# A change to a kernel

A Trainium2 kernel in Tile. Each change is traced through the code before it is run; then its result is given, and at the end why.

## The inputs

From the reference program:

~~~python
kernel_name = 'mk_xattn_ffn_d1_seqx_r4_fa3e8d'
~~~

The reference program's inputs, by name, type and shape:

~~~text
x: float32 [8, 256, 512]
fside_S2_0: float32 [256]
ctx_2048: float32 [8, 256, 512]
L0_xattn_k: float32 [32, 512]
L0_ffn_gate_w: float32 [8, 512]
L0_ffn_shared_wg: float32 [704, 512]
L0_ffn_shared_wu: float32 [704, 512]
L0_ffn_shared_wd: float32 [512, 704]
L0_ffn_exp_wg: float32 [8, 352, 512]
L0_ffn_exp_wu: float32 [8, 352, 512]
L0_ffn_exp_wd: float32 [8, 512, 352]
~~~

## The kernel

This version passes the check below.

~~~python
from contextlib import ExitStack
import concourse.bass as bass
import concourse.tile as tile
from concourse import mybir
from concourse.masks import make_identity
from concourse._compat import with_exitstack
F32 = mybir.dt.float32
I32 = mybir.dt.int32
AF = mybir.ActivationFunctionType
ALU = mybir.AluOpType
AX = mybir.AxisListType
PE = mybir.EngineType.PE
P = 128
B, D, L = 8, 256, 512
NH = 8
H = D // NH
NT = 16
R = D // NT
NTOK = NT * P
NLB = L // P
NCHUNK = 4
TPC = NT // NCHUNK
TC = TPC * P
NEXP = 8
FF = 352
F_TILES = [(0, 128), (128, 128), (256, 96)]
SFF = 2 * FF
NSF = 6
LAST = SFF % P
NGU = 2 * NLB * FF
NWD = len(F_TILES) * L
Q = 32
NQ = P // Q
HALVES = 2 * NTOK // P
CPE = NTOK // P
SQUARES = (7, 8, 9, 11, 12, 13, 14)
NPURE, NMIX, NCOND = 26, NEXP, 16
NSURE, NHALF = NPURE + NMIX, NMIX + NCOND
NBLK = NPURE + NHALF
HP = P // 2
SIN, SOUT = (0, 0, 1, 1), (0, 1, 1, 0)
BIN, BOUT = (1, 3, 0, 2), (0, 2, 1, 3)
STRAIGHT, TURNED = (6, 7, 4, 5, 3, 2, 5, 4), (2, 3)
TZ = [(d, d - 1) for d in STRAIGHT] + [(d - 1, d) for d in TURNED] + [(1, 0), (0, 1)]
NTZ = len(TZ) * HP
TZ_AT = {(0, 3): 0, (1, 3): 2, (0, 1): 4, (1, 2): 4, (0, 2): 6, (2, 3): 8}
TZ_10, TZ_01 = 10, 11
H9 = 10
EPS = 1e-5
CTXBUFS, TZBUFS = 5, 3
WARM, FILL = 5, 3
SCALE = 2.5
@with_exitstack
def tile_xattn_moe(
    ctx: ExitStack,
    tc: tile.TileContext,
    x: bass.AP,
    xv: bass.AP,
    cT: bass.AP,
    toep: bass.AP,
    skip: bass.AP,
    gwT: bass.AP,
    sgu: bass.AP,
    sd: bass.AP,
    egu: bass.AP,
    ed: bass.AP,
    out: bass.AP,
):
    nc = tc.nc
    V, G, A, T, S = nc.vector, nc.gpsimd, nc.scalar, nc.tensor, nc.sync
    ctx.enter_context(tc.manual_schedule())
    PS = bass.MemoryType.PSUM
    def pool(name, bufs=1, stack=ctx, **kw):
        return stack.enter_context(tc.tile_pool(name=name, bufs=bufs, **kw))
    shared_scope, conv_scope, ps_scope = ExitStack(), ExitStack(), ExitStack()
    const = pool("const")
    small = pool("small", 2)
    dram = pool("dram", space=bass.MemoryType.DRAM)
    rows = pool("rows", 4)
    shp = pool("shp", stack=shared_scope)
    cvp = pool("cvp", 3, stack=conv_scope, side="right")
    ps_acc = pool("ps_acc", 3, stack=ps_scope, space=PS)
    ps_tp = pool("ps_tp", 2, stack=ps_scope, space=PS)
    x1, x2, ctxT, tzs = {}, {}, {}, {}
    def load_tile(t):
        if t < NT:
            x1[t] = cvp.tile([P, L], F32, tag="x1", name=f"x1_{t}")
            S.dma_start(out=x1[t], in_=xv[t])
            ctxT[t] = cvp.tile([P, NLB + 2, B, R], F32, tag="ctx", name=f"ctxT_{t}", bufs=CTXBUFS)
            S.dma_start(out=ctxT[t], in_=cT[t])
    def load_residual(t):
        if 0 <= t < NT:
            x2[t] = shp.tile([P, L], F32, tag="x2", name=f"x2_{t}", bufs=9)
            S.dma_start(out=x2[t], in_=x[t])
    def load_toeplitz(h):
        if h < H:
            tzs[h] = cvp.tile([P, NTZ], F32, tag="tz", name=f"tz_{h}", bufs=TZBUFS)
            S.dma_start(out=tzs[h], in_=toep[h])
    load_tile(0)
    load_toeplitz(0)
    load_tile(1)
    load_toeplitz(1)
    ones = const.tile([P, P], F32, name="ones")
    G.memset(ones, 1.0)
    A.activation(const.tile([P, 1], F32, name="table_first"), ones[:, :1], AF.Sqrt)
    filler = rows.tile([P, 2 * P], F32, tag="xg", name="filler")
    G.memset(filler, 0.0)
    ident = const.tile([P, P], F32, name="ident")
    make_identity(nc, ident)
    skip_sb = const.tile([P, D], F32, name="skip_sb")
    S.dma_start(out=skip_sb, in_=skip.partition_broadcast(P))
    gw_sb = const.tile([P, NLB, 32], F32, name="gw_sb")
    G.memset(gw_sb, 0.0)
    S.dma_start(out=gw_sb[:, :, :NEXP], in_=gwT.rearrange("(k p) e -> p k e", p=P))
    load_tile(2)
    rank = const.tile([P, NEXP], F32, name="rank")
    base = const.tile([P, NEXP], F32, name="base")
    for e in range(NEXP):
        G.memset(rank[:, e : e + 1], float(NEXP - e))
        G.memset(base[:, e : e + 1], float(NTOK * e))
    upper = const.tile([P, P], F32, name="upper")
    G.memset(upper, 1.0)
    G.affine_select(
        out=upper,
        in_=upper,
        pattern=[[1, P]],
        compare_op=ALU.is_gt,
        fill=0.0,
        base=0,
        channel_multiplier=-1,
    )
    def iota(name, n, step, mult, base=0, dtype=F32):
        t = const.tile([P, n], dtype, name=name)
        G.iota(
            t,
            pattern=[[step, n]],
            base=base,
            channel_multiplier=mult,
            allow_small_or_imprecise_dtypes=True,
        )
        return t
    tokoff = iota("tokoff", NT, P, 1, base=-NTOK)
    lane = iota("lane", 1, 0, 1)
    place = const.tile([P, NEXP], F32, name="place")
    G.tensor_copy(place, base)
    xn_d = dram.tile([NTOK + P, L], F32, name="xn_d")
    xv_d = [dram.tile([P, L], F32, name=f"xv_d{t}") for t in range(NT)]
    cv_d = {t: dram.tile([P, L], F32, name=f"cv_d{t}") for t in SQUARES}
    NCOL = NEXP * CPE
    table = dram.tile([P * NCOL, 2], F32, name="table")
    zero = rows.tile([P, L], F32, tag="xg", name="zero")
    G.memset(zero, 0.0)
    S.dma_start(out=table.rearrange("(p c) f -> p (c f)", p=P), in_=zero[:, : 2 * NCOL])
    S.dma_start(out=xn_d[NTOK:, :], in_=zero)
    S.dma_start(out=out[NTOK:, :], in_=zero)
    entries = const.tile([P, NCHUNK, TPC, 2, 2], F32, name="entries")
    masks = []
    for n in range(2):
        G.tensor_copy(
            entries[:, :, :, n, 0], tokoff.rearrange("p (c i) -> p c i", c=NCHUNK)
        )
        masks.append(const.tile([P, 2 * TPC + 1, NEXP], F32, name=f"mask{n}"))
        G.memset(masks[n], 0.0)
    wsh = shp.tile([P, NLB, 2 * SFF], F32, name="wsh")
    wshd = shp.tile([P, NSF, L], F32, name="wshd")
    def load_shared():
        S.dma_start(out=wsh, in_=sgu)
        S.dma_start(
            out=wshd[:, : NSF - 1], in_=sd[: (NSF - 1) * P].rearrange("(t p) d -> p t d", p=P)
        )
        for half in range(2):
            S.dma_start(
                out=wshd[half * LAST : (half + 1) * LAST, NSF - 1], in_=sd[(NSF - 1) * P :]
            )
    def stats(mv, n, src):
        st = small.tile([P, V.BN_STATS_DIM], F32, tag="st", name=f"st{n}")
        V.bn_stats(st, src)
        V.bn_aggr(mv, st)
    eps = const.tile([P, 1], F32, name="eps")
    G.memset(eps, EPS)
    def root(n, var, scale):
        r = small.tile([P, 1], F32, tag="rstd", name=f"rstd{n}", bufs=3)
        A.activation(r, var, AF.Sqrt, scale=scale, bias=eps)
        return r
    def sums_of(src, scratch, n):
        mean = small.tile([P, 1], F32, tag="mean", name=f"mean{n}")
        var = small.tile([P, 1], F32, tag="var", name=f"var{n}")
        A.activation(scratch, src, AF.Identity, accum_out=mean)
        A.mul(mean, mean, -1.0 / L)
        A.activation(scratch, src, AF.Square, bias=mean, accum_out=var)
        return mean, var
    def bias_of(n, mean, r):
        nb = small.tile([P, 1], F32, tag="nb", name=f"nb{n}", bufs=3)
        A.mul(nb, mean, r)
        return r, nb
    def rstd_of(mv, n):
        r = root(n, mv[:, 1:2], 1.0)
        V.reciprocal(r, r)
        nb = small.tile([P, 1], F32, tag="nb", name=f"nb{n}", bufs=3)
        V.scalar_tensor_tensor(nb, mv[:, 0:1], -1.0, r, ALU.mult, ALU.mult)
        return r, nb
    def normed(xn, src, rb):
        A.activation(xn, src, AF.Identity, scale=rb[0], bias=rb[1])
    def transposed(dst, src, n):
        pt = ps_tp.tile([P, NLB, P], F32, tag="tp", name=f"pt{n}")
        for k in range(NLB):
            T.transpose(pt[:, k, :], src[:, k * P : (k + 1) * P], ident)
        A.copy(dst, pt)
    vT, convT, xfT, xn1, xn2 = {}, {}, {}, {}, {}
    def make_first_vT():
        vT[0] = cvp.tile([P, NLB, B, R], F32, tag="vT", name="vT_0")
        xn = xn1.pop(0)
        pt = ps_tp.tile([P, NLB, P], F32, tag="tp", name="ptv_0")
        for mb in range(NLB):
            k = BIN.index(mb)
            T.transpose(pt[:, k, :], xn[:, k * P : (k + 1) * P], ident)
        first = BIN.index(0)
        for at in slice(first, first + 1), slice(0, first), slice(first + 1, NLB):
            A.copy(vT[0][:, at].rearrange("p k b r -> p k (b r)"), pt[:, at])
    def make_vT(t):
        vT[t] = cvp.tile([P, NLB, B, R], F32, tag="vT", name=f"vT_{t}")
        transposed(vT[t].rearrange("p k b r -> p k (b r)"), xn1.pop(t), f"v_{t}")
    xq = {}
    def quarters(key, rows_d):
        xq[key] = cvp.tile([P, NQ, P], F32, tag="xq", name=f"xq_{key[0]}{key[1]}", bufs=3)
        for q in range(NQ):
            S.dma_start(
                out=xq[key][q * Q : (q + 1) * Q],
                in_=rows_d[:, q * P : (q + 1) * P].rearrange("(c b) m -> b c m", b=Q),
            )
    def squares_T(dst, key):
        V.transpose(
            dst.rearrange("p k (c b) -> p c k b", b=Q),
            xq.pop(key).rearrange("p c (k a) -> p c k a", a=Q),
        )
    ahead = {}
    def first_sums(t):
        if t >= NT:
            return
        xn1[t] = cvp.tile([P, NQ, NLB, Q], F32, tag="xn1", name=f"xn1_{t}", bufs=2)
        ahead[t] = sums_of(x1[t], xn1[t].rearrange("p s k a -> p (s k a)"), f"1_{t}")
    def first_root(t):
        mean, var = ahead[t]
        ahead[t] = mean, root(f"1_{t}", var, 1.0 / L)
    def first_norm(t):
        mean, r = ahead.pop(t)
        V.reciprocal(r, r)
        rb = bias_of(f"1_{t}", mean, r)
        xn = xn1.pop(t)
        normed(xn, x1.pop(t).rearrange("p (k s a) -> p s k a", s=NQ, a=Q), rb)
        A.dma_start(out=xv_d[t], in_=xn.rearrange("p s k a -> p (s k a)"))
    def square_vT(t):
        vT[t] = cvp.tile([P, NLB, B, R], F32, tag="vT", name=f"vT_{t}")
        squares_T(vT[t].rearrange("p k b r -> p k (b r)"), ("v", t))
    def second_norm(t, rb):
        xn = cvp.tile([P, L], F32, tag="xn2", name=f"xn2_{t}", bufs=2)
        normed(xn, x2[t], rb)
        A.dma_start(out=xn_d[t * P : (t + 1) * P, :], in_=xn)
        if t < NT - 1:
            return
        xn2[t] = cvp.tile([P, NLB, NQ, Q], F32, tag="xn1", name="xn2_kqa", bufs=2)
        A.copy(xn2[t], xn.rearrange("p (q k a) -> p k q a", q=NQ, a=Q))
    def xfT_of(t):
        c, i = divmod(t, TPC)
        if i == 0:
            xfT[c] = shp.tile([P, NLB, TPC, P], F32, tag="xfT", name=f"xfT_{c}", bufs=2)
        return xfT[c][:, :, i, :]
    def square_xfT(t):
        squares_T(xfT_of(t), ("f", t))
    def make_xfT(t):
        transposed(xfT_of(t), xn2.pop(t).rearrange("p k q a -> p (k q a)"), f"f_{t}")
    kvs, kss, boths = {}, {}, {}
    def head_cols(h):
        t, hh = divmod(h, 2)
        return t, slice(hh * NH, (hh + 1) * NH)
    def make_kv(h):
        if h >= H:
            return
        t, cols = head_cols(h)
        kv = cvp.tile([P, NLB, B, NH, NH], F32, tag="kv", name=f"kv_{h}")
        for mb in range(NLB):
            at = BIN.index(mb)
            G.tensor_tensor(
                kv[:, mb],
                vT[t][:, at, :, cols].unsqueeze(2).to_broadcast([P, B, NH, NH]),
                ctxT[t][:, at, :, cols].unsqueeze(3).to_broadcast([P, B, NH, NH]),
                ALU.mult,
            )
        kvs[h] = kv
        if h >= H9:
            ks = rows.tile([P, L], F32, tag="xg", name=f"ks_{h}")
            flat = kv.rearrange("p k b j i -> p k (b j i)")
            G.tensor_tensor(ks, flat[:, 0], flat[:, 1], ALU.add)
            td = cvp.tile([P, 2, P], F32, tag="td", name=f"td_{h}", bufs=2)
            tb = tzs[h][:, : 4 * P].rearrange("p (n m q) -> p n m q", n=2, m=2)
            G.tensor_tensor(td, tb[:, :, 0], tb[:, :, 1], ALU.subtract)
            kss[h] = ks, td
    def conv_products(h):
        kv, tz = kvs.pop(h).rearrange("p k b j i -> p k (b j i)"), tzs.pop(h)
        nine = h >= H9
        if nine:
            ks, td = kss.pop(h)
            same = ps_acc.tile([P, 2, L], F32, tag="acc", name=f"same_{h}")[:, 0]
        pss = {
            n: ps_acc.tile([P, 2, B, NH, NH], F32, tag="acc", name=f"cv_{h}_{n}")
            for n in ((1, 0) if nine else (0, 1))
        }
        places = [BOUT.index(lb) for lb in range(NLB)]
        banks = [pss[n // 2][:, n % 2].rearrange("p b j i -> p (b j i)") for n in places]
        half = slice(0, HP), slice(HP, P)
        whole = slice(0, P)
        total = [1, 2, 2, 3] if nine else [1, 2, 3, 4]
        left = [[n] * 2 for n in total]
        def product(lb, w, x, cols=whole):
            here = [n for n in range(2) if cols.start <= n * HP < cols.stop]
            first = left[lb][here[0]] == total[lb]
            for n in here:
                left[lb][n] -= 1
            T.matmul(
                banks[lb][cols],
                lhsT=w,
                rhs=x,
                start=first,
                stop=left[lb][here[0]] == 0,
            )
        def of(at, n=2, rows=whole):
            return tz[rows, at * HP : (at + n) * HP]
        def diagonal():
            for lb in range(NLB):
                product(lb, of(TZ_01 if SIN[lb] else TZ_10, 1), kv[:, lb], half[1 - SOUT[lb]])
            for lb in range(NLB):
                rows = half[SIN[lb]]
                at = TZ_10 if SIN[lb] else TZ_01
                product(lb, of(at, 1, rows), kv[rows, lb], half[SOUT[lb]])
        if h == 0:
            order = [(0, 1), (0, 2), (0, 3), (1, 2), (1, 3), None, (2, 3)]
        elif not nine:
            order = [None, (0, 2), (1, 2), (0, 1), (0, 3), (1, 3), (2, 3)]
        else:
            order = [(0, 1), (2, 3)]
            T.matmul(same, lhsT=of(TZ_AT[0, 2]), rhs=ks, start=True, stop=True)
            again, turned = [
                rows.tile([P, L], F32, tag="xg", name=f"{name}_{h}") for name in ("same", "turned")
            ]
            for n in range(2):
                A.copy(turned[half[n]], same[half[1 - n]])
            A.copy(again, same)
            boths[h] = {2: again, 3: turned}
        for pair in order:
            if pair is None:
                diagonal()
            else:
                mb, lb = pair
                product(lb, of(TZ_AT[pair]), kv[:, mb])
        if nine:
            product(3, td[:, 0], kv[:, 0])
            diagonal()
            product(2, td[:, 1], kv[:, 1])
        return pss
    def weigh(h, n, ps):
        t, cols = head_cols(h)
        if t not in convT:
            convT[t] = cvp.tile([P, NLB, B, R], F32, tag="conv", name=f"convT_{t}")
        for i, lb in enumerate(BOUT[2 * n : 2 * n + 2]):
            if lb in boths.get(h, ()):
                bank = ps[:, i].rearrange("p b j i -> p (b j i)")
                V.tensor_tensor(bank, bank, boths[h].pop(lb), ALU.add)
        prod = cvp.tile([P, 2 * B, NH, NH], F32, tag="prod", name=f"prod_{h}_{n}", bufs=1)
        two = slice(2 * n, 2 * n + 2)
        V.tensor_tensor(
            prod,
            ps.rearrange("p k b j i -> p (k b) j i"),
            ctxT[t][:, 2 + 2 * n : 4 + 2 * n, :, cols]
            .rearrange("p k b i -> p (k b) i")
            .unsqueeze(2)
            .to_broadcast([P, 2 * B, NH, NH]),
            ALU.mult,
        )
        V.tensor_reduce(
            convT[t][:, two, :, cols].rearrange("p k b j -> p (k b) j"), prod, AX.X, ALU.add
        )
    skips, sums = {}, {}
    BY_HEAD = "p k b (h i) -> p (k b h) i"
    def skip_products(t):
        if t >= NT:
            return
        s = cvp.tile([P, NLB, B, R], F32, tag="skip", name=f"skip_{t}")
        G.tensor_tensor(s, vT[t], ctxT[t][:, :NLB], ALU.mult)
        flat = s.rearrange("p k b r -> p (k b) r")
        G.tensor_tensor(
            flat,
            flat,
            skip_sb[:, t * R : (t + 1) * R].unsqueeze(1).to_broadcast([P, NLB * B, R]),
            ALU.mult,
        )
        skips[t] = s
    def skip_sum(t):
        if t >= NT:
            return
        n = 2 * B * 2
        sums[t] = small.tile([P, 3 * n], F32, tag="w", name=f"w_{t}")
        V.tensor_reduce(
            sums[t][:, : 2 * n], skips[t].rearrange(BY_HEAD, i=NH), AX.X, ALU.add
        )
    def skip_turn(t):
        if t >= NT:
            return
        n = 2 * B * 2
        for half in range(2):
            A.copy(
                sums[t][half * HP : (half + 1) * HP, 2 * n :],
                sums[t][(1 - half) * HP : (2 - half) * HP, :n],
            )
    def skip_spread(t):
        if t >= NT:
            return
        G.tensor_tensor(
            skips[t].rearrange(BY_HEAD, i=NH),
            ctxT[t][:, 2:].rearrange(BY_HEAD, i=NH),
            sums.pop(t)[:, 2 * B * 2 :].unsqueeze(2).to_broadcast([P, NLB * B * 2, NH]),
            ALU.mult,
        )
    def add_skip(t):
        V.tensor_tensor(convT[t], convT[t], skips.pop(t), ALU.add)
    res = {}
    def residual_T(t):
        pt = ps_tp.tile([P, NLB, P], F32, tag="tp", name=f"ptr_{t}")
        for k in range(NLB):
            T.transpose(pt[:, k, :], convT[t][:, k].rearrange("p b r -> p (b r)"), ident)
        res[t] = pt
    def residual_squares(t):
        rt = rows.tile([P, NQ, NLB, Q], F32, tag="xT", name=f"rt_{t}", bufs=3)
        V.transpose(
            rt,
            convT[t].rearrange("p k b r -> p k (b r)").rearrange("p k (j b) -> p j k b", b=Q),
        )
        S.dma_start(out=cv_d[t], in_=rt.rearrange("p j k a -> p (j k a)"))
        rd = rows.tile([P, NQ, NLB, Q], F32, tag="xT", name=f"rd_{t}", bufs=3)
        for j in range(NQ):
            S.dma_start(
                out=rd[j * Q : (j + 1) * Q].rearrange("p i k a -> p i (k a)"),
                in_=cv_d[t][:, j * P : (j + 1) * P].rearrange("(i b) m -> b i m", b=Q),
            )
        res[t] = rd.rearrange("p i k a -> p (i k a)")
    def add_residual(t):
        if t not in SQUARES:
            add_residual_T(t)
            return
        V.tensor_tensor(x2[t], x2[t], res.pop(t), ALU.add)
    def add_residual_T(t):
        ps = res.pop(t).rearrange("p k (i a) -> p k i a", a=Q)
        v = x2[t].rearrange("p (i k a) -> p k i a", i=NQ, a=Q)
        V.tensor_tensor(v, v, ps, ALU.add)
    lg, plT, picks = {}, {}, {}
    scatters = []
    def route_logits(c):
        pl = ps_tp.tile([P, TC], F32, tag="tp", name=f"pl_{c}")
        for k in range(NLB):
            T.matmul(
                pl[32 * k : 32 * (k + 1)],
                lhsT=gw_sb[:, k, :],
                rhs=xfT[c][:, k].rearrange("p i t -> p (i t)"),
                start=True,
                stop=True,
            )
        lg[c] = small.tile([P, TC], F32, tag="lg", name=f"lg_{c}")
        A.copy(lg[c], pl)
    def route_T(c):
        plT[c] = ps_tp.tile([P, TPC, P], F32, tag="tp", name=f"plT_{c}")
        for i in range(TPC):
            T.transpose(plT[c][:, i, :], lg[c][:, i * P : (i + 1) * P], ident)
    shape = [P, TPC, NEXP]
    def along(t):
        return t.unsqueeze(2).to_broadcast(shape)
    def route_scores(c):
        logit = small.tile(shape, F32, tag="logit", name=f"logit_{c}")
        V.tensor_reduce(
            logit,
            plT[c].rearrange("p i (k e) -> p i e k", k=NLB)[:, :, :NEXP, :],
            AX.X,
            ALU.add,
        )
        A.activation(plT[c][:, :, :NEXP], logit, AF.Sigmoid)
    def route_pick(c):
        def rt(name, s=shape, dtype=F32):
            return small.tile(s, dtype, tag=name, name=f"{name}_{c}")
        ps = plT.pop(c)
        def pt(n, m=NEXP):
            return ps[:, :, 32 * n : 32 * n + m]
        score, left, key = pt(0), pt(1), pt(2)
        best = rt("best", [P, TPC])
        top, sel = [], []
        for n in range(2):
            src = left if n else score
            top.append(rt(f"top{n}", [P, TPC]))
            sel.append(rt(f"sel{n}"))
            V.tensor_reduce(top[n], src, AX.X, ALU.max)
            V.tensor_tensor(key, src, along(top[n]), ALU.is_equal)
            V.tensor_tensor(key, key, rank.unsqueeze(1).to_broadcast(shape), ALU.mult)
            V.tensor_reduce(best, key, AX.X, ALU.max)
            V.tensor_tensor(sel[n], key, along(best), ALU.is_equal)
            if n == 0:
                V.scalar_tensor_tensor(left, sel[0], -2.0, score, ALU.mult, ALU.add)
        second, den = pt(3, 1)[:, :, 0], ps[:, :, 3 * 32 + 1]
        V.tensor_reduce(second, left, AX.X, ALU.max)
        V.tensor_tensor(den, top[0], second, ALU.add)
        V.tensor_scalar(den, den, 1e-20, 1.0 / SCALE, ALU.add, ALU.mult)
        V.reciprocal(den, den)
        entry = entries[:, c]
        for n in range(2):
            V.tensor_tensor(entry[:, :, n, 1], top[n], den, ALU.mult)
        mask = masks[c % 2]
        V.tensor_tensor(key, key, along(best), ALU.is_equal)
        V.tensor_tensor(mask[:, TPC : 2 * TPC], sel[0], key, ALU.add)
        picks[c] = (sel, entry, mask)
    ranks = {}
    def route_ranks(c):
        _, _, mask = picks[c]
        ps = ps_tp.tile([P, TPC + 1, NEXP], F32, tag="tp", name=f"rk_{c}")
        for n in range(TPC + 1):
            T.matmul(
                ps.rearrange("p i e -> p (i e)"),
                lhsT=ones if n else upper,
                rhs=mask[:, TPC - n : 2 * TPC + 1 - n].rearrange("p i e -> p (i e)"),
                start=(n == 0),
                stop=(n == TPC),
            )
        ranks[c] = ps
    def route_places(c):
        def rt(name, s=shape, dtype=F32):
            return small.tile(s, dtype, tag=name, name=f"{name}_{c}")
        sel, entry, _ = picks.pop(c)
        ps = ranks.pop(c)
        pos = ps[:, :TPC]
        V.tensor_tensor(pos, pos, place.unsqueeze(1).to_broadcast(shape), ALU.add)
        V.tensor_tensor(place, place, ps[:, TPC], ALU.add)
        for n in range(2):
            at, to = rt("at"), rt(f"to{n}", [P, TPC], I32)
            V.tensor_tensor(at, pos, sel[n], ALU.mult)
            with nc.allow_low_precision(reason="whole numbers below 2**14"):
                V.tensor_reduce(to, at, AX.X, ALU.add)
            for i in range(TPC):
                ins = G.indirect_dma_start(
                    out=table,
                    out_offset=bass.IndirectOffsetOnAxis(ap=to[:, i : i + 1], axis=0),
                    in_=entry[:, i, n, :],
                    in_offset=None,
                    bounds_check=P * NCOL - 1,
                    oob_is_err=True,
                )
                tc.declare_no_dep(ins.ins, group="table", reason="no two rows have one place")
                tc.add_to_no_dep_group("table", ins.ins)
                scatters.append(ins)
    hTs = {}
    owed = []
    def up_step(c, ft):
        if ft == 0:
            hTs[c] = shp.tile([P, NSF, TC], F32, tag="hT", name=f"hT_{c}")
        rhs = [xfT[c][:, k].rearrange("p i t -> p (i t)") for k in range(NLB)]
        pair = ps_acc.tile([P, 2, TC], F32, tag="acc", name=f"gu_{c}_{ft}")
        def product(n, m0, m):
            ps = pair[:, n]
            for k in range(NLB):
                T.matmul(
                    ps, lhsT=wsh[:, k, m0 : m0 + m], rhs=rhs[k], start=(k == 0), stop=(k == NLB - 1)
                )
            return ps
        if ft < NSF - 1:
            w = P
            g = product(0, ft * 2 * P, P)
            u = product(1, ft * 2 * P + P, P)
        else:
            w = LAST
            g = product(0, ft * 2 * P, 2 * w)
            u = g[w:]
        sg = shp.tile([P, TC], F32, tag="sg", name=f"sg_{c}_{ft}", bufs=2)
        A.activation(sg[:w], g[:w], AF.Sigmoid)
        def rest():
            V.tensor_tensor(sg[:w], sg[:w], g[:w], ALU.mult)
            if ft < NSF - 1:
                V.tensor_tensor(hTs[c][:, ft, :], sg, u, ALU.mult)
                return
            for half in range(2):
                V.tensor_tensor(
                    by_half(hTs[c][half * w : (half + 1) * w, ft], half),
                    by_half(sg[:w], half),
                    by_half(u, half),
                    ALU.mult,
                )
        owed.append(rest)
    def by_half(a, half):
        return a.rearrange("p (i h t) -> p i h t", h=2, t=P)[:, :, half]
    pair, both = [], []
    def down_step(c, i):
        t = c * TPC + i
        if i % 2 == 0:
            both.append(ps_acc.tile([P, 2, L], F32, tag="acc", name=f"dn_{t}"))
        ps = both[-1][:, i % 2]
        for ft in range(NSF - 1):
            T.matmul(
                ps,
                lhsT=hTs[c][:, ft, i * P : (i + 1) * P],
                rhs=wshd[:, ft, :],
                start=(ft == 0),
                stop=False,
            )
        pair.append((t, ps))
        if i % 2 == 0:
            return
        for half, (tt, pp) in enumerate(pair):
            at = slice(half * LAST, (half + 1) * LAST)
            j = tt - c * TPC
            T.matmul(
                pp,
                lhsT=hTs[c][at, NSF - 1, j * P : (j + 1) * P],
                rhs=wshd[at, NSF - 1, :],
                start=False,
                stop=True,
            )
        ready = pair[:]
        pair.clear()
        def rest():
            for tt, pp in ready:
                V.tensor_tensor(x2[tt], pp, x2[tt], ALU.add)
                S.dma_start(out=out[tt * P : (tt + 1) * P, :], in_=x2[tt])
        owed.append(rest)
    def down_steps(c, i, n):
        for j in range(i, i + n):
            down_step(c, j)
    steps = []
    for c in range(NCHUNK):
        steps += [(8 * c + 10, up_step, c, ft) for ft in range(NSF)]
        n = 2 if c < NCHUNK - 2 else 1
        steps += [(8 * c + 10, down_steps, c, i, n) for i in range(0, TPC, n)]
    def settle():
        while owed:
            owed.pop(0)()
    def g(name, s, dtype=F32):
        return const.tile(s, dtype, name=name)
    def block_experts():
        V.tensor_tensor(place, place, base, ALU.subtract)
        counts = small.tile([P, TC], F32, tag="lg", name="counts")
        full = counts[:, : NEXP * CPE].rearrange("p (e i) -> p e i", i=CPE)
        V.tensor_tensor(
            full,
            place.unsqueeze(2).to_broadcast([P, NEXP, CPE]),
            thresh.unsqueeze(1).to_broadcast([P, NEXP, CPE]),
            ALU.is_gt,
        )
        nblk = g("nblk", [P, NEXP])
        V.tensor_reduce(nblk, full, AX.X, ALU.add)
        V.tensor_scalar_max(nblk, nblk, 1.0)
        ends = g("ends", [P, 2 * NEXP])
        V.tensor_copy(ends[:, 0:1], nblk[:, 0:1])
        for e in range(1, NEXP):
            V.tensor_tensor(ends[:, e : e + 1], ends[:, e - 1 : e], nblk[:, e : e + 1], ALU.add)
        gap = g("gap", [P, NEXP])
        V.tensor_scalar(gap, nblk, -1.0, float(CPE), ALU.mult, ALU.add)
        V.memset(gap[:, NEXP - 1 :], 1000.0)
        full_k = [P, NPURE, NEXP]
        past = counts[:, : NEXP * NPURE].rearrange("p (k e) -> p k e", e=NEXP)
        V.tensor_tensor(
            past,
            blockno.unsqueeze(2).to_broadcast(full_k),
            ends[:, :NEXP].unsqueeze(1).to_broadcast(full_k),
            ALU.is_ge,
        )
        ek = g("ek", [P, NPURE], I32)
        with nc.allow_low_precision(reason="whole numbers below 8"):
            V.tensor_reduce(ek, past[:, :, : NEXP - 1], AX.X, ALU.add)
        V.tensor_tensor(past, past, gap.unsqueeze(1).to_broadcast(full_k), ALU.mult)
        col = g("col", [P, NPURE])
        V.tensor_reduce(col, past, AX.X, ALU.add)
        V.tensor_tensor(col, col, blockno, ALU.add)
        pick = g("pick", [P, NPURE])
        V.tensor_scalar(pick, col, lane, None, ALU.is_equal)
        return ek, pick, nblk, ends
    def half_experts(nblk, ends):
        odd = g("odd", [P, NEXP])
        V.scalar_tensor_tensor(odd, nblk, -float(P), place, ALU.mult, ALU.add)
        V.tensor_scalar(odd, odd, float(HP), None, ALU.is_gt)
        V.tensor_scalar(ends[:, :NEXP], ends[:, :NEXP], 2.0, None, ALU.mult)
        V.tensor_scalar(nblk, nblk, 2.0, None, ALU.mult)
        begin = g("begin", [P, 1])
        V.tensor_scalar_max(begin, ends[:, NEXP - 1 : NEXP], 2.0 * NPURE)
        for e in range(NEXP):
            at = NEXP + e
            V.tensor_tensor(
                ends[:, at : at + 1],
                ends[:, at - 1 : at] if e else begin,
                odd[:, e : e + 1],
                ALU.add,
            )
        skip_by = g("skip_by", [P, 2 * NEXP])
        most = NEXP - 1
        V.tensor_scalar(skip_by[:, :NEXP], nblk, -1.0, float(HALVES), ALU.mult, ALU.add)
        V.tensor_tensor(skip_by[:, NEXP:-1], skip_by[:, :most], nblk[:, 1:], ALU.add)
        V.tensor_tensor(skip_by[:, NEXP:-1], skip_by[:, NEXP:-1], odd[:, :most], ALU.subtract)
        turn = skip_by[:, most:NEXP]
        V.tensor_scalar(turn, turn, nblk[:, 0:1], ends[:, most:NEXP], ALU.add, ALU.add)
        V.tensor_scalar(turn, turn, begin, -float(HALVES * NEXP), ALU.subtract, ALU.add)
        V.memset(skip_by[:, -1:], 4096.0)
        segs = [P, NHALF, 2 * NEXP]
        past = small.tile([P, TC], F32, tag="lg", name="past_half")[:, : NHALF * 2 * NEXP]
        past = past.rearrange("p (i e) -> p i e", e=2 * NEXP)
        V.tensor_tensor(
            past,
            halfno.unsqueeze(2).to_broadcast(segs),
            ends.unsqueeze(1).to_broadcast(segs),
            ALU.is_ge,
        )
        V.tensor_tensor(past, past, skip_by.unsqueeze(1).to_broadcast(segs), ALU.mult)
        half = g("half", [P, NHALF])
        V.tensor_reduce(half, past, AX.X, ALU.add)
        V.tensor_tensor(half, half, halfno, ALU.add)
        experts = [P, NHALF, NEXP - 1]
        V.tensor_tensor(
            past[:, :, : NEXP - 1],
            half.unsqueeze(2).to_broadcast(experts),
            expert_thresh.unsqueeze(1).to_broadcast(experts),
            ALU.is_ge,
        )
        eh = g("eh", [P, NHALF], I32)
        with nc.allow_low_precision(reason="whole numbers below 8"):
            V.tensor_reduce(eh, past[:, :, : NEXP - 1], AX.X, ALU.add)
        any_half = g("any_half", [P, 2, NHALF])
        for n in range(2):
            V.tensor_scalar(any_half[:, n], half, float(-n), lane2, ALU.add, ALU.is_equal)
        first_half = g("first_half", [P, NEXP])
        V.tensor_scalar(first_half, first_block, lane, None, ALU.is_equal)
        used = g("used", [P, 1], I32)
        V.tensor_copy(used, ends[:, 2 * NEXP - 1 :])
        return eh, any_half, first_half, used
    def load_table():
        tab = const.tile([P, P, 2], F32, name="tab")
        second, first = slice(HP, P), slice(0, HP)
        by_block = table.rearrange("(k b) f -> k b f", b=P)
        most = P - 16
        for p0, p1, to, k0, half in (
            (0, P, first, 0, second),
            (0, most, second, 1, first),
            (most, P - 1, second, most + 1, first),
            (P - 1, P, second, 0, first),
        ):
            ins = S.dma_start(out=tab[p0:p1, to], in_=by_block[k0 : k0 + p1 - p0, half])
            for s in scatters:
                tc.add_manual_dep(
                    ins.ins,
                    s.ins.name,
                    mybir.DependencyInfo(
                        mybir.DependencyClass.Sync, mybir.DependencyReason.DATA
                    ),
                    reason="the table's rows come from all of them",
                )
        return tab
    row = g("row", [P, NBLK], I32)
    second_row = g("second_row", [HP, NMIX], I32)
    gate = g("gate", [P, NBLK])
    def lay_rows(to, ps, name, at=slice(0, P)):
        spare = g(name, [P, to.shape[1]])
        V.tensor_scalar(spare[at], ps, 0.0, lane[at], ALU.is_equal, ALU.mult)
        V.scalar_tensor_tensor(to, ps, float(NTOK), spare[at], ALU.add, ALU.add)
    def slots(tab, pick):
        ps = ps_tp.tile([P, 2, NPURE], F32, tag="tp", name="slots_ps")
        for f in range(2):
            T.matmul(ps[:, f, :], lhsT=tab[:, :, f], rhs=pick, start=True, stop=True)
        lay_rows(row[:, :NPURE], ps[:, 0, :], "spare")
        V.tensor_copy(gate[:, :NPURE], ps[:, 1, :])
    def half_slots(any_half, first_half):
        ps = ps_tp.tile([P, 3, NHALF], F32, tag="tp", name="halves_ps")
        halves = [slice(n * HP, (n + 1) * HP) for n in range(2)]
        for f in range(2):
            for n in range(2):
                T.matmul(
                    ps[halves[0], f],
                    lhsT=tab[:, halves[n], f],
                    rhs=any_half[:, n],
                    start=(n == 0),
                    stop=(n == 1),
                )
        for at, f, to in ((1, 0, 0), (1, 1, 1), (0, 0, 2)):
            T.matmul(
                ps[halves[at], to, :NMIX],
                lhsT=tab[:, halves[1], f],
                rhs=first_half,
                start=True,
                stop=True,
            )
        for n, m in enumerate((NHALF, NMIX)):
            at, cols = halves[n], slice(NPURE, NPURE + m)
            lay_rows(row[at, cols], ps[at, 0, :m], f"spare_{n}", at)
            V.tensor_copy(gate[at, cols], ps[at, 1, :m])
        lay_rows(second_row, ps[halves[0], 2, :NMIX], "spare_2", halves[0])
    def first_of_all(t):
        mv = small.tile([P, V.BN_AGGR_DIM], F32, tag="mv", name=f"mvp_{t}")
        stats(mv, f"p_{t}", x1[t])
        xn1[t] = cvp.tile([P, L], F32, tag="xn1", name=f"xn1_{t}", bufs=2)
        r = root(f"p_{t}", mv[:, 1:2], 1.0)
        V.reciprocal(r, r)
        V.tensor_scalar(xn1[t], x1.pop(t), mv[:, 0:1], r, ALU.subtract, ALU.mult)
    first_of_all(0)
    warm = ps_acc.tile([P, 2, L], F32, tag="acc", name="warm")[:, 0, : 2 * P]
    def fill(n):
        for _ in range(n):
            T.matmul(warm, lhsT=ones, rhs=filler, start=True, stop=True)
    fill(WARM)
    make_first_vT()
    fill(FILL)
    make_kv(0)
    first_of_all(1)
    make_kv(1)
    skip_products(0)
    lane2 = iota("lane2", 1, 0, 2)
    blockno = iota("blockno", NPURE, 1, 0)
    halfno = iota("halfno", NHALF, 1, 0, base=2 * NPURE)
    thresh = iota("thresh", CPE, P, 0, base=P)
    expert_thresh = iota("expert_thresh", NEXP - 1, HALVES, 0, base=HALVES)
    first_block = iota("first_block", NEXP, CPE, 0, base=-1)
    G.memset(first_block[:, 0:1], float(P - 1))
    todo = iter(steps)
    done = 0
    def step():
        nonlocal done
        _, f, *a = next(todo)
        f(*a)
        done += 1
    for h in range(H):
        t, odd = divmod(h, 2)
        load_toeplitz(h + 2)
        if not odd:
            load_tile(t + 3)
            load_residual(t - 1)
        elif t == NT - 1:
            load_residual(t)
        if h == 3:
            load_shared()
        if odd and t + 2 < NT:
            first_root(t + 2)
        c, r = divmod(h - 10, 8)
        if c >= 0 and r == 2:
            route_scores(c)
        settle()
        pss = conv_products(h)
        if h > 1 and not odd:
            skip_turn(t)
        if not odd:
            first_sums(t + 2)
        elif t + 2 < NT:
            first_norm(t + 2)
            quarters(("v", t + 2), xv_d[t + 2])
        nine, picks_here = h >= H9, c >= 0 and r == 2
        if not nine:
            weigh(h, 0, pss[0])
        if odd and t > 0:
            add_residual(t - 1)
            mv = small.tile([P, V.BN_AGGR_DIM], F32, tag="mv", name=f"mv_{h}")
            stats(mv, f"2_{t}", x2[t - 1])
            rt = root(f"2_{t}", mv[:, 1:2], 1.0)
            V.reciprocal(rt, rt)
            nb = small.tile([P, 1], F32, tag="nb", name=f"nb2_{t}", bufs=3)
            V.tensor_scalar(nb, mv[:, 0:1], rt, -1.0, ALU.mult, ALU.mult)
            second_norm(t - 1, (rt, nb))
            quarters(("f", t - 1), xn_d[(t - 1) * P : t * P, :])
        if not odd and t > 0:
            add_skip(t - 1)
            if t - 1 in SQUARES:
                residual_squares(t - 1)
            if t + 1 < NT:
                square_vT(t + 1)
            if t > 1 and not picks_here:
                square_xfT(t - 2)
        if picks_here:
            route_pick(c)
        if c >= 0 and r == 4:
            route_places(c)
        if nine:
            weigh(h, 1, pss[1])
            weigh(h, 0, pss[0])
            if picks_here:
                square_xfT(t - 2)
        else:
            weigh(h, 1, pss[1])
        if odd or h == 0:
            skip_sum(t + odd)
        if h == 0:
            skip_turn(0)
        if h == 0:
            make_vT(1)
        if h == 0:
            make_kv(2)
        if not odd:
            skip_spread(t)
        if h > 0:
            make_kv(h + 2)
        if not odd:
            skip_products(t + 1)
        while done < h - 9 + h // (H - 1) and steps[done][0] <= h:
            settle()
            step()
        if not odd and t > 0 and t - 1 not in SQUARES:
            residual_T(t - 1)
        if c >= 0:
            if r == 0:
                route_logits(c)
            if r == 1:
                route_T(c)
            if r == 3:
                route_ranks(c)
    last_t, last_c = NT - 1, NCHUNK - 1
    settle()
    add_skip(last_t)
    square_xfT(last_t - 1)
    step()
    residual_T(last_t)
    settle()
    add_residual(last_t)
    mv = small.tile([P, V.BN_AGGR_DIM], F32, tag="mv", name="mv_last")
    stats(mv, "2_last", x2[last_t])
    second_norm(last_t, rstd_of(mv, "_last"))
    step()
    make_xfT(last_t)
    conv_scope.close()
    wgu_pool = pool("wgu", side="right", reuse_waits="tile")
    wgu_sb = wgu_pool.tile([P, NEXP, NGU], F32, name="wgu_sb")
    for e in range(NEXP):
        S.dma_start(out=wgu_sb[:, e], in_=egu[e])
    step()
    assert done == len(steps) - NSF - TPC
    route_logits(last_c)
    settle()
    step()
    route_T(last_c)
    route_scores(last_c)
    route_pick(last_c)
    settle()
    step()
    route_ranks(last_c)
    route_places(last_c)
    ek, pick, nblk, ends = block_experts()
    eh, any_half, first_half, used = half_experts(nblk, ends)
    tab = load_table()
    settle()
    for n in range(3):
        step()
        settle()
    step()
    slots(tab, pick)
    half_slots(any_half, first_half)
    settle()
    xn_q = xn_d.rearrange("t (q l) -> (t q) l", q=NQ)
    xgs, xTs, eks = {}, {}, {}
    late = []
    def send_late():
        while late:
            send, *half = late.pop()
            send(*half)
    picked_ds = {}
    def rows_in(b):
        return P if b < NSURE else HP
    def gather(b):
        n = rows_in(b)
        own = rows if b < NSURE else spare
        picked = own.tile([P, L], F32, tag="picked", name=f"picked_{b}", bufs=2 if b < NSURE else 1)
        G.indirect_dma_start(
            out=picked[:n],
            out_offset=None,
            in_=xn_d,
            in_offset=bass.IndirectOffsetOnAxis(ap=row[:n, b : b + 1], axis=0),
            bounds_check=NTOK + P - 1,
            oob_is_err=True,
        )
        picked_d = dram.tile([n, L], F32, name=f"picked_d_{b}")
        S.dma_start(out=picked_d, in_=picked[:n])
        picked_ds[b] = picked_d
    def bring(b):
        n, picked_d = rows_in(b), picked_ds.pop(b)
        xgs[b] = (rows if b < NSURE else spare).tile([P, NQ, P], F32, tag="xg", name=f"xg_{b}")
        for q in range(NQ):
            S.dma_start(
                out=xgs[b][q * Q : (q + 1) * Q, : n // Q],
                in_=picked_d[:, q * P : (q + 1) * P].rearrange("(c b) m -> b c m", b=Q),
            )
    def load_ek(b):
        i = b - NPURE
        e = nc.values_load(
            ek[0:1, b : b + 1] if i < 0 else eh[0:1, i : i + 1], engines=[PE], min_val=0,
            max_val=NEXP - 1 if i >= 0 else min(b, NEXP - 1),
            skip_runtime_bounds_check_because="an expert is a count of at most seven",
        )
        eks[b] = [(slice(0, P if i < 0 else HP), e)]
        if 0 <= i < NMIX:
            eks[b].append((slice(HP, P), i))
    def weights(sb, b, e, at, n):
        most = NEXP if b >= NPURE else min(b + 1, NEXP)
        w = sb[:, :most].rearrange("p e f -> p (e f)")
        at = e * sb.shape[2] + at
        return w[:, at : at + n] if isinstance(e, int) else w[:, bass.ds(at, n)]
    def block_T(b):
        own = (rows, 3) if b < NSURE else (spare, 1)
        nq = rows_in(b) // Q
        xTs[b] = own[0].tile([P, NLB, NQ, Q], F32, tag="xT", name=f"xT_{b}", bufs=own[1])
        V.transpose(
            xTs[b][:, :, :nq].rearrange("p k c b -> p c k b"),
            xgs.pop(b)[:, :nq].rearrange("p c (k a) -> p c k a", a=Q),
        )
    AHEAD = 2
    FIRST = 7
    seq = list(range(NPURE))
    for i in range(NMIX):
        seq.insert(FIRST + i + i // 4 * 4, NPURE + i)
    for k in range(AHEAD + 3):
        gather(seq[k])
        if k:
            bring(seq[k - 1])
    for k in range(AHEAD):
        load_ek(seq[k])
    for k in range(TPC):
        step()
        settle()
        if k <= AHEAD:
            block_T(seq[k])
    ps_scope.close()
    shared_scope.close()
    wd_pool = pool("wd", reuse_waits="tile")
    wd_sb = wd_pool.tile([P, NEXP, NWD], F32, name="wd_sb")
    def load_wd(e):
        if e >= NEXP:
            return
        wde = wd_sb[:, e].rearrange("p (t d) -> p t d", d=L)
        S.dma_start(
            out=wde[:, 0:2, :], in_=ed[e, 0 : 2 * P].rearrange("(t p) d -> p t d", p=P)
        )
        S.dma_start(out=wde[: FF - 2 * P, 2, :], in_=ed[e, 2 * P : FF])
    for e in range(AHEAD):
        load_wd(e)
    blk = pool("blk", 3, reuse_waits="tile")
    ps_y = pool("ps_y", 2, space=PS, reuse_waits="tile")
    ps_b = pool("ps_b", 2, space=PS, reuse_waits="tile")
    spare = pool("spare", reuse_waits="tile")
    ps_spare = pool("ps_spare", space=PS, reuse_waits="tile")
    NF = len(F_TILES)
    hs, hTb = {}, {}
    def block_up(k, last):
        n = rows_in(k)
        ps = (ps_b if k < NSURE else ps_spare).tile([P, 2, L], F32, tag="up", name=f"up_{k}")
        for m in range(2):
            for j in range(NLB):
                for at, e in eks[k]:
                    T.matmul(
                        ps[at, m, :FF],
                        lhsT=xTs[k][:, j].rearrange("p c b -> p (c b)")[:, at],
                        rhs=weights(wgu_sb, k, e, (m * NLB + j) * FF, FF),
                        start=(j == 0),
                        stop=(j == NLB - 1),
                    )
        hk = (blk if k < NSURE else spare).tile([P, FF], F32, tag="h", name=f"h_{k}")
        A.activation(hk[:n], ps[:n, 0, :FF], AF.Sigmoid)
        V.tensor_tensor(hk[:n], hk[:n], ps[:n, 0, :FF], ALU.mult)
        xTs.pop(k)
        if not last:
            V.tensor_tensor(hk[:n], hk[:n], ps[:n, 1, :FF], ALU.mult)
            hs[k] = hk
            return
        hp = blk.tile([P, NF, NQ, Q], F32, tag="hp", name=f"hp_{k}", bufs=1)
        for q0, q1, n in ((0, NQ - 1, NF), (NQ - 1, NQ, NF - 1)):
            squares = slice(q0 * NF * Q, (q0 * NF + (q1 - q0) * n) * Q)
            V.tensor_tensor(
                hp[:, :n, q0:q1].rearrange("p t q a -> p q t a"),
                hk[:, squares].rearrange("p (q t a) -> p q t a", t=n, a=Q),
                ps[:, 1, squares].rearrange("p (q t a) -> p q t a", t=n, a=Q),
                ALU.mult,
            )
        hs[k] = hp
    def last_hT(k):
        hp = hs.pop(k).rearrange("p t q a -> p (t q a)")
        pt = ps_y.tile([P, NF, P], F32, tag="dn", name=f"hT_ps_{k}")
        hT = blk.tile([P, NF, NQ, Q], F32, tag="hT", name=f"hTb_{k}")
        for ft, (f0, fw) in enumerate(F_TILES):
            T.transpose(pt[:fw, ft], hp[:, f0 : f0 + fw], ident)
        A.copy(hT[:, : NF - 1].rearrange("p t c b -> p t (c b)"), pt[:, : NF - 1])
        V.tensor_copy(hT[:fw, NF - 1].rearrange("p c b -> p (c b)"), pt[:fw, NF - 1])
        hTb[k] = hT
    def block_hT(k):
        hk = hs.pop(k)
        hT = (blk if k < NSURE else spare).tile([P, NF, NQ, Q], F32, tag="hT", name=f"hTb_{k}")
        for c in range(rows_in(k) // Q):
            for q in range(NQ):
                n = min(NF, FF // Q - q * NF)
                V.transpose(
                    hT[q * Q : (q + 1) * Q, :n, c],
                    hk[c * Q : (c + 1) * Q, q * NF * Q : (q * NF + n) * Q].rearrange(
                        "p (t a) -> p t a", a=Q
                    ),
                )
        hTb[k] = hT
    def block_down(k):
        if k < NSURE:
            ps = ps_y.tile([P, L], F32, tag="dn", name=f"y_{k}")
        else:
            ps = ps_spare.tile([P, 2, L], F32, tag="up", name=f"y_{k}")[:, 0]
        hT = hTb.pop(k)
        for ft, (_, fw) in enumerate(F_TILES):
            for at, e in eks[k]:
                T.matmul(
                    ps[at],
                    lhsT=hT[:fw, ft].rearrange("p c b -> p (c b)")[:, at],
                    rhs=weights(wd_sb, k, e, ft * L, L)[:fw],
                    start=(ft == 0),
                    stop=(ft == NF - 1),
                )
        y = (blk if k < NSURE else spare).tile([P, L], F32, tag="y", name=f"ys_{k}", bufs=4 if k < NSURE else 1)
        n = rows_in(k)
        A.activation(y[:n], ps[:n], AF.Copy, scale=gate[:n, k : k + 1])
        def send(at, index, col):
            G.indirect_dma_start(
                out=out,
                out_offset=bass.IndirectOffsetOnAxis(
                    ap=index[: at.stop - at.start, col : col + 1], axis=0
                ),
                in_=y[at],
                in_offset=None,
                bounds_check=NTOK + P - 1,
                oob_is_err=True,
                compute_op=ALU.add,
            )
        send(eks[k][0][0], row, k)
        if len(eks[k]) > 1:
            late.append((send, slice(HP, P), second_row, k - NPURE))
    more = nc.values_load(
        used[0:1, 0:1], min_val=2 * NPURE, max_val=2 * NPURE + NHALF,
        skip_runtime_bounds_check_because="the rows fill at most so many halves",
    )
    def rest_of_blocks():
        with tc.If(more > 2 * NPURE + NMIX):
            for b in range(NSURE, NBLK):
                gather(b)
                bring(b)
                load_ek(b)
                block_T(b)
                block_up(b, False)
                block_hT(b)
                block_down(b)
    last = NSURE - 1
    for k in range(NSURE):
        if k + AHEAD < NSURE:
            load_ek(seq[k + AHEAD])
            if k > 0:
                block_T(seq[k + AHEAD])
        load_wd(k + AHEAD)
        if k + AHEAD + 3 < NSURE:
            gather(seq[k + AHEAD + 3])
        if k + AHEAD + 2 < NSURE:
            bring(seq[k + AHEAD + 2])
        send_late()
        if k == FIRST - 1:
            rest_of_blocks()
        block_up(seq[k], k == last)
        if k < last:
            block_hT(seq[k])
        if 2 <= k < last - 1:
            block_down(seq[k - 2])
        if k >= last - 2:
            block_down(seq[k - 1])
    last_hT(seq[last])
    block_down(seq[last])
def _orders():
    import numpy as np
    l = np.arange(L).reshape(NLB, 2, HP)
    ins = [l[mb, ::-1] if SIN[mb] else l[mb] for mb in BIN]
    outs = [l[lb, ::-1] if SOUT[lb] else l[lb] for lb in BOUT]
    ins, outs = [np.concatenate(o).reshape(L) for o in (ins, outs)]
    return ins, outs, outs.reshape(NLB, NQ, Q).transpose(1, 0, 2).reshape(L)
def _laid_out(a):
    import numpy as np
    def by_quarter(w):
        return w.reshape(NQ, NLB, Q, -1).transpose(1, 0, 2, 3).reshape(L, -1)
    ins, outs, rows = _orders()
    a = {n: v[..., rows] if v.shape[-1] == L and n != "L0_xattn_k" else v for n, v in a.items()}
    a["L0_ffn_shared_wd"], a["L0_ffn_exp_wd"] = (
        a["L0_ffn_shared_wd"][rows],
        a["L0_ffn_exp_wd"][:, rows],
    )
    ins, outs = np.argsort(rows)[ins], np.argsort(rows)[outs]
    lag = np.arange(HP)[None, :] - np.arange(HP)[:, None]
    padded = np.concatenate([np.zeros((H, P), np.float32), a["L0_xattn_k"]], axis=1)
    toep = np.concatenate(
        [
            np.concatenate([padded[:, P + d * HP + lag] for d in above_below], axis=1)
            for above_below in TZ
        ],
        axis=2,
    )
    x = a["x"].reshape(B, NT, R, L).transpose(1, 0, 2, 3).reshape(NT, P, L)
    c = a["ctx_2048"].reshape(B, NT, R, L)
    c = np.concatenate([c[..., ins], c[..., outs[2 * P :]]], axis=-1).reshape(B, NT, R, NLB + 2, P)
    g, u = a["L0_ffn_shared_wg"].T, a["L0_ffn_shared_wu"].T
    cols = [w[:, f : f + P] for f in range(0, SFF, P) for w in (g, u)]
    sgu = np.concatenate(cols, axis=1)
    sgu = by_quarter(sgu).reshape(NLB, P, 2 * SFF).transpose(1, 0, 2)
    gu = np.stack([a["L0_ffn_exp_wg"], a["L0_ffn_exp_wu"]], axis=1)
    gu = gu.reshape(NEXP, 2, FF, NQ, NLB, Q).transpose(0, 3, 5, 1, 4, 2)
    nf = len(F_TILES)
    squares = [q * nf + t for t in range(nf) for q in range(NQ) if q * nf + t < FF // Q]
    order = [s * Q + a for s in squares for a in range(Q)]
    return {
        "x": x,
        "xv": x[..., ins],
        "cT": c.transpose(1, 4, 3, 0, 2),
        "toep": toep,
        "skip": a["fside_S2_0"],
        "gwT": by_quarter(a["L0_ffn_gate_w"].T),
        "sgu": sgu,
        "sd": a["L0_ffn_shared_wd"].T,
        "egu": gu.reshape(NEXP, P, NGU),
        "ed": a["L0_ffn_exp_wd"].transpose(0, 2, 1)[:, order],
    }
def kernel(**inputs):
    import numpy as _np
    import concourse.bacc as _bacc
    from concourse.bass_utils import run_bass_kernel_spmd as _run
    given = _laid_out({n: _np.asarray(v) for n, v in inputs.items()})
    nc = _bacc.Bacc("TRN2", target_bir_lowering=False, num_devices=1)
    arrays, args = {}, []
    for name, a in given.items():
        a = _np.ascontiguousarray(a)
        arrays[f"in_{name}_dram"] = a
        args.append(
            nc.dram_tensor(
                f"in_{name}_dram", a.shape, mybir.dt.from_np(a.dtype), kind="ExternalInput"
            ).ap()
        )
    args.append(nc.dram_tensor("out_0_dram", (NTOK + P, L), F32, kind="ExternalOutput").ap())
    with tile.TileContext(nc) as tc:
        tile_xattn_moe(tc, *args)
    r = _run(nc, [arrays], core_ids=[0])
    o = r.results[0]["out_0_dram"][:NTOK, _np.argsort(_orders()[2])].reshape(NT, B, R, L)
    return _np.ascontiguousarray(o.transpose(1, 0, 2, 3)).reshape(B, D, L)
~~~

## The check

Each version is built for the chip and then run in the instruction-level simulator with its race detector on. The run must end, and the outputs must be finite and agree with the reference within bounds. A version can fail by a data race, a semaphore race, a deadlock, NaN or inf, wrong values, a read of memory that it has not written, or a refusal by the build. The simulator fills memory that was never written with NaN and refuses most reads of bytes that still belong to an earlier tile. Tile gives a tile its slot at its first write; tiles of one tag take their slots in the order in which the code first writes them, while other ready work may be reordered; a deadlock over slots is found when the kernel is built.

## Change 1, to the kernel above

~~~diff
--- before.py
+++ after.py
@@ -309,11 +309,12 @@
         banks = [pss[n // 2][:, n % 2].rearrange("p b j i -> p (b j i)") for n in places]
         half = slice(0, HP), slice(HP, P)
         whole = slice(0, P)
-        total = [1, 2, 2, 3] if nine else [1, 2, 3, 4]
-        left = [[n] * 2 for n in total]
+        others = [0, 1, 1, 2] if nine else [0, 1, 2, 3]
+        total = [[n + 1 + (half_of != SOUT[lb]) for half_of in range(2)] for lb, n in enumerate(others)]
+        left = [list(n) for n in total]
         def product(lb, w, x, cols=whole):
             here = [n for n in range(2) if cols.start <= n * HP < cols.stop]
-            first = left[lb][here[0]] == total[lb]
+            first = left[lb][here[0]] == total[lb][here[0]]
             for n in here:
                 left[lb][n] -= 1
             T.matmul(
@@ -321,17 +322,17 @@
                 lhsT=w,
                 rhs=x,
                 start=first,
-                stop=left[lb][here[0]] == 0,
+                stop=all(left[lb][n] == 0 for n in here),
             )
         def of(at, n=2, rows=whole):
             return tz[rows, at * HP : (at + n) * HP]
         def diagonal():
-            for lb in range(NLB):
-                product(lb, of(TZ_01 if SIN[lb] else TZ_10, 1), kv[:, lb], half[1 - SOUT[lb]])
-            for lb in range(NLB):
-                rows = half[SIN[lb]]
-                at = TZ_10 if SIN[lb] else TZ_01
-                product(lb, of(at, 1, rows), kv[rows, lb], half[SOUT[lb]])
+            for same_in, same_out in ((True, True), (True, False), (False, False)):
+                for lb in range(NLB):
+                    n = SIN[lb] if same_in else 1 - SIN[lb]
+                    at = TZ_01 if (n == 0) == (same_in == same_out) else TZ_10
+                    cols = half[SOUT[lb] if same_out else 1 - SOUT[lb]]
+                    product(lb, of(at, 1, half[n]), kv[half[n], lb], cols)
         if h == 0:
             order = [(0, 1), (0, 2), (0, 3), (1, 2), (1, 3), None, (2, 3)]
         elif not nine:
~~~

### Trace

1. The diff, hunk by hunk.
- Hunk 1, counters in `conv_products`: `total` becomes a count per bank and per output half, `left` copies it, and `first` compares against the half's own total. It sets the `start` flags of the matmuls into `banks[lb]`, PSUM tag "acc".
- Hunk 2, `stop`: it now needs `left` at 0 for every half in `here`.
- Hunk 2, `diagonal`: the 128-row product into `half[1 - SOUT[lb]]` is split into two 64-row products. It touches `tz` columns `TZ_10`, `TZ_01`, `kv[half[n], lb]` and `banks[lb][cols]`.

2. What the two blocks hold. `TZ[10] = (1, 0)`: rows 0-63 hold lag block d=1, rows 64-127 hold d=0. `TZ[11] = (0, 1)`: rows 0-63 hold d=0, rows 64-127 hold d=1. The old first loop for SIN=0 used `TZ_10` on all rows into half `1 - SOUT`: d1 on kv rows 0-63, d0 on rows 64-127. The old second loop gave d0 on rows `half[SIN]` into half `SOUT`.

3. The three new passes for SIN=0 (lb 0, 1), with `at = TZ_01 if (n == 0) == (same_in == same_out) else TZ_10`.
- (True, True): n=0, True==True, `TZ_01` rows 0-63 = d0, into `SOUT`. This is the old second loop.
- (True, False): n=0, True==False, `TZ_10` rows 0-63 = d1, into `1 - SOUT`.
- (False, False): n=1, False==True, `TZ_10` rows 64-127 = d0, into `1 - SOUT`.

The last two add up to the old first loop.

4. The same for SIN=1 (lb 2, 3).
- (True, True): n=1, False==True, `TZ_10` rows 64-127 = d0, into `SOUT`, as the old `at = TZ_10 if SIN[lb]`.
- (True, False): n=1, False==False, `TZ_01` rows 64-127 = d1, into `1 - SOUT`.
- (False, False): n=0, True==True, `TZ_01` rows 0-63 = d0, into `1 - SOUT`.

The old first loop used `TZ_01` whole: d0 on the upper rows, d1 on the lower. The terms agree. Each `lhsT` is [64, 64] and starts at the same partition as `rhs` (0 or 64), 512 columns wide, and the output starts at partition 0 or 64. All rows read were loaded by `load_toeplitz` and `make_kv`.

5. Counts. With `SOUT = (0, 1, 1, 0)`, not nine: totals [1,2], [3,2], [4,3], [4,5]. Whole products: lb1 gets (0,1); lb2 gets (0,2), (1,2); lb3 gets (0,3), (1,3), (2,3). That is 0, 1, 2, 3, equal to `others`. Nine: totals [1,2], [3,2], [3,2], [3,4]. Whole products: lb1 (0,1); lb3 (2,3) and `td[:, 0]`; lb2 `td[:, 1]`; so 0, 1, 1, 2. Every `left` reaches 0 on the last matmul of its half, so `stop` is set there.

6. `start` flags, h=0. Whole products open lb1, lb2, lb3 with `here = [0, 1]` and `left == total`. All later ones find `left` lowered and run without `start`. lb0 half 0 starts in pass 1, half 1 in pass 2. These are different partitions, 0-63 and 64-127. The Trainium skill, PSUM — Partial Sum Buffer, states that a first matmul clears the bits only in the quadrants it writes, so the second `start` leaves half 0 alone. Pass 3 adds into lb0 half 1.

7. `start` flags, 0<h<10 and h>=10. For h=1..9 the diagonal runs first: pass 1 starts half `SOUT`, pass 2 starts half `1 - SOUT`, pass 3 adds. Does a later whole product restart? For lb1 `here[0] = 0`, `left[1][0]` = 1 against a total of 3, so no. For h=10..31, lb1 and lb3 open whole, and lb0 and lb2 open in the diagonal by halves. The last `product(2, td[:, 1], ...)` sees `left[2][0]` = 1 against 3 and adds. In program order the sums are right, and each bank is its own 2 KiB (`[P, 2, 512]` fp32, `n % 2`).

8. Row tiles on TensorE. Banks: `places` = [0, 2, 1, 3], so lb0 and lb2 lie in `pss[0]`, and lb1 and lb3 in `pss[1]`. The twelve matmuls, as (row start, bank, output partitions):
- pass 1: (0, lb0, 0-63), (0, lb1, 64-127), (64, lb2, 64-127), (64, lb3, 0-63)
- pass 2: (0, lb0, 64-127), (0, lb1, 0-63), (64, lb2, 0-63), (64, lb3, 64-127)
- pass 3: (64, lb0, 64-127), (64, lb1, 0-63), (0, lb2, 0-63), (0, lb3, 64-127)

Does one bank and quadrant now receive writes from two row tiles? In pass 2, lb0 partitions 64-127 are written from rows 0-63. In pass 3, four instructions later, the same bytes are written from rows 64-127. The same holds for lb1, lb2 and lb3. In the old code each bank had one 64-row product only, on other partitions than its 128-row product, so this pair is new.

9. What orders that pair? Both are TensorE instructions, and no other engine touches the bank between them, so Tile gives them queue order alone. The Trainium skill, TensorE: Matmul & The Clock Gate, states that matmuls start and end in program order, but that those in different row groups run at once, starting about 4 ns apart, against about 216 ns for 512 columns. Start and end order therefore does not separate the writes. The PSUM page states that different row tiles may not access one bank at the same time, that software must synchronise them, and that a collision was measured at 4 or more fp32 columns.

10. Do the three matmuls in between separate the pair? Pass 2 lb1 is on rows 0-63 too, but on array columns 0-63 against 64-127 for lb0. Pass 2 lb2 and lb3 use rows 64-127. The four of pass 2 fill four different 64x64 tiles and can overlap. Pass 3 lb0 reuses the tile (64, 64) of pass 2 lb3. On the chip that reuse may delay it until lb3 has streamed, and lb3 ends after lb0. That makes a physical overlap less likely, but it is no semaphore wait, and the Trainium skill does not say that tile reuse counts as synchronisation. No line of the new `diagonal` adds a wait.

11. Remaining places. No tile, tag or DMA is added, so slots and space are unchanged. `weigh` reads `pss` after the last write as Tile tracks it. The removed loops carried no waits of their own.

12. Weighing. Terms, counts and flags (steps 3 to 7) are right, so wrong values, NaN and unwritten reads should not arise. The one open fault is the pair of writes from row tiles 0 and 64 into the same bank and partitions, first met in `diagonal` at h=0 and repeated on every head. It is unordered on every schedule. A refusal by the build is possible, and so is a pass if the tile reuse of step 10 is taken as order. The most likely first report is a PSUM bank conflict from the race detector.

Verdict before the run: it fails with a data race (chance of passing: 35 in 100).

### Result

The version failed with a data race.

~~~text
PsumBankConflict: PSUM bank conflict (core 0): PE WRITE(cv_0_0_251) and the earlier PE WRITE(cv_0_0_251) both use PSUM bank 2, partitions 64-95, and nothing orders them: the earlier instruction is PE instruction #22 and engine PE is only synchronized with PE instructions through #9. PSUM collision: two Tensor Engine matmuls from different row tiles (stationary operands at SBUF partitions 0 and 64, tiling mode 64x64) write the same PSUM bank quadrant (partitions 64-127 and 64-127) without ordering. The PE array runs different row tiles of one tiling mode concurrently; on trn2 this is NRT error 1004 (PSUM_COLLISION) at 4 or more fp32 columns per matmul and silently wrong sums at 1-2 columns.
Prior Instruction I-262 :  PE Matmult out=[dt.float32@cv_0_0_251_set+65536:[[1024, 64], [1, 512]]] in=[dt.float32@kv_0_210_set:[[2048, 64], [1, 512]], dt.float32@tz_0_84_set+640:[[768, 64], [1, 64]]] start_tensor_calc=True stop_tensor_calc=False tile_size=(64, 64) tile_position=(0, 64) 
Current Instruction I-266 :  PE Matmult out=[dt.float32@cv_0_0_251_set+65536:[[1024, 64], [1, 512]]] in=[dt.float32@kv_0_210_set+131072:[[2048, 64], [1, 512]], dt.float32@tz_0_84_set+49792:[[768, 64], [1, 64]]] start_tensor_calc=False stop_tensor_calc=True tile_size=(64, 64) tile_position=(64, 64) 
~~~

## Trying a fix

Steps 8 and 9 found it: PE #22 is pass 2 on lb0 from row 0, I-266 is pass 3 from row 64, both on partitions 64-127. A repair can put a semaphore wait between the passes; an ACT read of pass 2's last bank supplies it for all four banks.

~~~diff
--- before.py
+++ after.py
@@ -103,5 +103,6 @@
     ones = const.tile([P, P], F32, name="ones")
     G.memset(ones, 1.0)
-    A.activation(const.tile([P, 1], F32, name="table_first"), ones[:, :1], AF.Sqrt)
+    seen = const.tile([P, 1], F32, name="table_first")
+    A.activation(seen, ones[:, :1], AF.Sqrt)
     filler = rows.tile([P, 2 * P], F32, tag="xg", name="filler")
     G.memset(filler, 0.0)
@@ -329,5 +330,8 @@
         def diagonal():
             for same_in, same_out in ((True, True), (True, False), (False, False)):
-                for lb in range(NLB):
+                if not same_in:
+                    rows = half[1 - SOUT[-1]]
+                    A.copy(seen[rows], banks[-1][rows, :1])
+                for lb in range(NLB) if same_in else reversed(range(NLB)):
                     n = SIN[lb] if same_in else 1 - SIN[lb]
                     at = TZ_01 if (n == 0) == (same_in == same_out) else TZ_10
~~~

The copy waits for pass 2's lb3, the last matmul of that pass. Pass 3 now opens with lb3, whose write must wait for the copy, so PE is synchronized through all of pass 2 before any pass 3 write. No space is added, and the products and counts stay. The new risk is the ACT read of a partial sum before its group's stop; the PSUM page allows such a synchronised read. Chance of passing: 84 in 100.

The patched version stopped with an error in the simulator.

~~~text
RuntimeError: Attempt to read from psum tensor cv_0_1_252 but that data is in the middle of an accumulation group. 
~~~

### A second try, on top of the first

The first cause stands; the patch fell short. The run stopped at the added copy, so the message neither confirms nor denies that the wait closed the race. The copy read bank lb3 in cv_0_1, head 0's pss[1]. At h=0, (0, 3) starts that bank; pass 2's product into half 1 is followed by pass 3 and (2, 3), so left stays above 0 and stop is not set. The simulator refuses reads of such an open group. The wait must therefore come without a read of such an open group. The copy can take a column of ones instead, held by add_manual_dep with a Sync edge until pass 2's last matmul completes; the same edge makes every pass 3 matmul wait for the copy. In load_table the first argument is the waiting instruction, the second the earlier one.

~~~diff
--- before.py
+++ after.py
@@ -319,5 +319,5 @@
             for n in here:
                 left[lb][n] -= 1
-            T.matmul(
+            return T.matmul(
                 banks[lb][cols],
                 lhsT=w,
@@ -328,14 +328,25 @@
         def of(at, n=2, rows=whole):
             return tz[rows, at * HP : (at + n) * HP]
+        def after(later, earlier):
+            tc.add_manual_dep(
+                later.ins,
+                earlier.ins.name,
+                mybir.DependencyInfo(
+                    mybir.DependencyClass.Sync, mybir.DependencyReason.DATA
+                ),
+                reason="two row tiles write one bank",
+            )
         def diagonal():
             for same_in, same_out in ((True, True), (True, False), (False, False)):
                 if not same_in:
-                    rows = half[1 - SOUT[-1]]
-                    A.copy(seen[rows], banks[-1][rows, :1])
-                for lb in range(NLB) if same_in else reversed(range(NLB)):
+                    turn = A.copy(seen, ones[:, :1])
+                    after(turn, ins)
+                for lb in range(NLB):
                     n = SIN[lb] if same_in else 1 - SIN[lb]
                     at = TZ_01 if (n == 0) == (same_in == same_out) else TZ_10
                     cols = half[SOUT[lb] if same_out else 1 - SOUT[lb]]
-                    product(lb, of(at, 1, half[n]), kv[half[n], lb], cols)
+                    ins = product(lb, of(at, 1, half[n]), kv[half[n], lb], cols)
+                    if not same_in:
+                        after(ins, turn)
         if h == 0:
             order = [(0, 1), (0, 2), (0, 3), (1, 2), (1, 3), None, (2, 3)]
~~~

The copy no longer touches PSUM, so the refused read is gone. The edges run from PE to ACT and back to PE, so pass 3 waits for a semaphore that follows pass 2's last matmul, and queue order covers the other three. The code order of the edges forms no cycle, and no space is added. The main risk is that the edges, used in print only between DMAs, are not turned into waits between compute instructions. Chance of passing: 77 in 100.

The patched version passed the check.

The run confirms that the `Sync` edges from PE to ACT and back give the waits, so the detector accepts pass 2 before pass 3; the patched version was not run on a chip. It cures the fault and keeps the three split passes. It orders more than the fault needs: every pass 3 product waits for all of pass 2, not only its own bank's product, and for the copy in ACT's queue.

## Why change 1 failed

The rule stands in the message and in the PSUM page: different row tiles must not write one bank and quadrant at once, and software has to synchronise them. The original kernel gave each of these banks one 64-row product only, so no two row tiles of one tiling mode wrote the same bank. Whether the three matmuls in between keep the pair apart on a chip is not run.

The trace in hindsight. Steps 8 and 9 decided it: they named the bank, the partitions and the two row tiles of the reported pair. The result settles step 12's doubts: the build accepted the kernel, and the detector did not take the tile reuse of step 10 as order. Step 8's account of the old code looks at `diagonal` alone: lb1, lb2 and lb3 also take 128-row products over all 128 partitions, the partitions of their 64-row product included, so what kept the old code clear is that no bank had two 64-row products.

To carry over. When matmuls from several row tiles write one PSUM bank, accumulating or not, list row start, bank and output partitions of each matmul; two different row tiles of one tiling mode writing the same bank and quadrant need between them a wait that covers the earlier matmul's completion, or an explicit drain, since program order on TensorE does not separate them.
